# A change to a kernel

A Trainium2 kernel in raw Bass. Each change is traced through the code before it is run; then its result is given, and at the end why.

## The inputs

From the reference program:

~~~python
kernel_name = 'mk_seq_preln_d1_jaxref_r8_d16aee'
_drawn_inputs = setup_inputs
def setup_inputs(seed: int=0):
    np.random.seed(seed)
    _w = jnp.asarray
    def _L0_attn_setup():
        import jax, jax.numpy as jnp
        import numpy as np
        LN_EPS = 1e-05
        def _phi(x):
            return jax.nn.elu(x) + 1.0
        key = jax.random.key(seed)
        ks = jax.random.split(key, 5)
        B, N, D = (4, 1024, 128)
        s = 1.0 / np.sqrt(D)
        return {'H': jax.random.normal(ks[0], (B, N, D), dtype=jnp.float32), 'W_qkv': jax.random.normal(ks[1], (3 * D, D), dtype=jnp.float32) * s, 'b_qkv': jax.random.normal(ks[2], (3 * D,), dtype=jnp.float32) * 0.01, 'W_proj': jax.random.normal(ks[3], (D, D), dtype=jnp.float32) * s, 'b_proj': jax.random.normal(ks[4], (D,), dtype=jnp.float32) * 0.01, 'gamma': jnp.ones((D,), dtype=jnp.float32), 'beta': jnp.zeros((D,), dtype=jnp.float32)}
    _L0_attn_in = _L0_attn_setup()
    def _L0_ffn_setup():
        import jax, jax.numpy as jnp
        import numpy as np
        D_MODEL = 128
        HIDDEN = 512
        N_EXPERTS = 8
        TOP_K = 2
        key = jax.random.key(seed)
        k_x, k_r, k_w1, k_w2 = jax.random.split(key, 4)
        x = jax.random.normal(k_x, (2, 128, D_MODEL), dtype=jnp.float32)
        Wr = jax.random.normal(k_r, (D_MODEL, N_EXPERTS), dtype=jnp.float32) * 0.02
        W1 = jax.random.normal(k_w1, (N_EXPERTS, D_MODEL, HIDDEN), dtype=jnp.float32) * 0.02
        W2 = jax.random.normal(k_w2, (N_EXPERTS, HIDDEN, D_MODEL), dtype=jnp.float32) * 0.02
        return {'x': x, 'Wr': Wr, 'W1': W1, 'W2': W2}
    _L0_ffn_in = _L0_ffn_setup()
    _d = {'L0_attn_H': _L0_attn_in['H'], 'L0_attn_W_qkv': _L0_attn_in['W_qkv'], 'L0_attn_b_qkv': _L0_attn_in['b_qkv'], 'L0_attn_W_proj': _L0_attn_in['W_proj'], 'L0_attn_b_proj': _L0_attn_in['b_proj'], 'L0_attn_gamma': _L0_attn_in['gamma'], 'L0_attn_beta': _L0_attn_in['beta'], 'L0_ffn_Wr': _L0_ffn_in['Wr'], 'L0_ffn_W1': _L0_ffn_in['W1'], 'L0_ffn_W2': _L0_ffn_in['W2']}
    _x0 = _d['L0_attn_H']
    _d['L0_attn_H'] = jax.random.normal(jax.random.fold_in(jax.random.key(seed), 1), (16, 256, 128), dtype=_x0.dtype)
    del _x0
    return _d
def setup_inputs(seed=0):
    import zlib
    import numpy as np
    out = dict(_drawn_inputs(seed))
    spreads = {'L0_attn_gamma': (1.0, 0.2), 'L0_attn_beta': (0.0, 0.1)}
    factors = {'L0_ffn_Wr': 4.756, 'L0_ffn_W1': 4.547, 'L0_ffn_W2': 4.492}
    for name, (base, spread) in spreads.items():
        noise = np.random.default_rng([zlib.crc32(name.encode()), seed]).standard_normal(out[name].shape)
        drawn = base * np.exp(spread * noise) if base else spread * noise
        out[name] = jnp.asarray(drawn.astype(out[name].dtype))
    for name, factor in factors.items():
        out[name] = (out[name] * factor).astype(out[name].dtype)
    return out
~~~

## The kernel

This version passes the check below. Parts that the changes do not touch are left out, as marked.

~~~python
from contextlib import ExitStack
import concourse.bass as bass
from concourse import mybir
ALU = mybir.AluOpType
ACT = mybir.ActivationFunctionType
AX = mybir.AxisListType
F32 = mybir.dt.float32
F16 = mybir.dt.float16
BF16 = mybir.dt.bfloat16
I32 = mybir.dt.int32
P = 128
LN_EPS = 1e-5
DEN_MIN = 1e-6
NEG_HUGE = -3.0e38
class Item:
    def __init__(self, unroll, j, c, j_min=0):
        self.unroll, self.j, self.c = unroll, j, c
        self.n = unroll * j + c
        self.least = unroll * (j if isinstance(j, int) else j_min) + c
    def slot(self, k):
        return self.c % k
    def round(self):
        return self.j + self.c // self.unroll
    def least_round(self):
        return self.least // self.unroll
def build(nc, x, wqkv_t, b_all, wproj_t, gamma, beta, w_router, w1, w2, out):
    D = wproj_t.shape[0]
    TOK = x.shape[0] * x.shape[1] * x.shape[2] // D
    E = w_router.shape[1]
    HID = w1.shape[1] // E
    HEADS = 16
    HD = D // HEADS
    CH = HID // P
    TB = 2
    SEQ = TB * P
    NB = TOK // SEQ
    VW = D + HEADS
    UB = 4
    PT = 2 * TB
    REGION = TOK + P
    ROW = D + 4
    MEAN, RSTD, GATE, TOKEN = D, D + 1, D + 2, D + 3
    NT = TOK // P + E - 1
    UT = 6
    LAG_B, LAG_T = 8, 5
    assert D == P and NB % UB == 0 and HID % P == 0
    R = SEQ // HEADS
    assert R == HEADS == 16
    rows_dram = nc.dram_tensor("expert_rows", [E * REGION, ROW], F32, kind="Internal").ap()
    with ExitStack() as ctx:
        def sb(name, shape, dt=F32):
            return ctx.enter_context(nc.sbuf_tensor(name, shape, dt))
        def ps(name, shape):
            return ctx.enter_context(nc.psum_tensor(name, shape, F32))
        def sem(name):
            return ctx.enter_context(nc.semaphore(name))
# ... lines 57 to 75 left out
        before = sb("before", [P, P], F16)
# ... lines 77 to 90 left out
        moments = sb("moments", [P, 2, 3, TB, 2])
# ... lines 92 to 98 left out
        exp_k = sb("exp_k", [P, 2, TB, D])
        phi_q = sb("phi_q", [P, 2, SEQ])
        phi_k = sb("phi_k", [P, 2, TB, D])
        v_sb = sb("v_sb", [P, 2, TB, VW])
        kv_sb = sb("kv_sb", [P, 2, VW])
# ... lines 104 to 117 left out
        chosen = sb("chosen", [P, PT, E], F16)
# ... lines 119 to 126 left out
        pos_sel = sb("pos_sel", [P, PT, E])
# ... lines 128 to 153 left out
        sum_ps = bank[2][:, 0:VW]
        q_ps = bank[3][:, 0:SEQ]
        kv_ps = bank[4][:, :].rearrange("p (t c) -> p t c", t=TB)
        num_ps = bank[5][:, 0:TB * VW].rearrange("p (t c) -> p t c", t=TB)
        proj_ps = [bank[6 + h][:, :].rearrange("p (t k c) -> p t k c", t=TB, k=2) for h in range(2)]
        logit_ps = bank[2][:, 256:256 + PT * E].rearrange("p (t e) -> p t e", t=PT)
        rank_ps = bank[2][:, 320:320 + PT * E].rearrange("p (t e) -> p t e", t=PT)
        count_ps = bank[2][:, 384:384 + E]
        wr_mean_ps = bank[7][:, 0:E]
# ... lines 163 to 165 left out
        S = {n: sem(n) for n in (
# ... lines 167 to 169 left out
            "stats1_done", "moments1_done", "moments3_done", "eps_added", "rstd_done", "nb1_done",
            "xn_done", "xx_done", "resid_done", "xnT_in_ps", "xnT_done", "q_in_ps", "kv_in_ps",
            "expk_done", "v_done", "expq_done", "phik_done", "phiq_done", "sum_in_ps",
            "kvsum_done", "num_in_ps", "den_done", "rden_done", "attn_done", "regrouped_done",
            "attnT_in_ps", "attnT_done", "proj_in_ps", "moments2_done", "x1_done", "x1T_in_ps",
            "x1T_done", "stats3_done", "row_tail_done",
            "logits_in_ps", "logits_read", "top1_done", "is_top_done", "key_done",
            "top_key_done", "chosen_done", "rest_done", "top2_done", "diff_done", "gap_done",
            "exp_gap_done", "gate_den_done", "n_chosen_done", "ranks_in_ps", "pos_sel_done",
            "seen_done", "pos_done", "counts_in_ps", "table_step", "table_done",
            "got_n_done", "got_in_ps", "got_T_done", "w1_tile_done", "hid_in_ps", "hid_done",
# ... lines 181 to 185 left out
        X_CHUNKS = [(0, 1), (1, 2), (2, 4), (4, NB)]
        def pass_1(eng, step):
            def peeled(s):
                def at(lag):
                    return Item(UB, (s - lag) // UB, (s - lag) % UB) if 0 <= s - lag < NB else None
                step(s, at)
            first = 2 * UB
            for s in range(first):
                peeled(s)
            with eng.Fori(first // UB, NB // UB) as j:
                for u in range(UB):
                    step(u, lambda lag: Item(UB, j, u - lag, first // UB))
            for s in range(NB, NB + LAG_B):
                peeled(s)
        def pass_2(eng, step):
            def peeled(s):
                def at(lag):
                    return Item(UT, (s - lag) // UT, (s - lag) % UT) if 0 <= s - lag < NT else None
                step(at)
# ... lines 205 to 212 left out
        def pair(b):
            return UB // 2 * b.j + b.c // 2
        def span(b1, b5, b6):
            there = [k for k, b in enumerate((b1, b5, b6)) if b is not None]
            return (there[0], there[-1] + 1) if there else (0, 0)
        def u_count(b1, b5, b6):
            return next(b.n + lag for b, lag in ((b1, 1), (b5, 5), (b6, 6)) if b is not None)
        def x_tile(b, t):
            return x_sb[:, bass.ds(b.n, 1), t * D:t * D + D].rearrange("p a d -> p (a d)")
        block = ctx.enter_context(nc.Block())
        @block.sync
        def _(sp):
            def load_x(c):
                lo, hi = X_CHUNKS[c]
                sp.dma_start(x_sb[:, lo:hi, :], x[:, lo:hi, :]).then_inc(x_in[c], 16)
            load_x(0)
            sp.dma_start(wqkv[:, :], wqkv_t).then_inc(S["weights_in"], 16)
            load_x(1)
            load_x(2)
# ... lines 232 to 239 left out
            def step(at):
                t = at(0)
                if t is not None:
                    row = sp.value_load(tile_row[0:1, bass.ds(t.n, 1)], min_val=0, max_val=E * REGION - P)
                    if t.least >= UT:
                        sp.wait_ge(S["done_ready"], t.n - UT + 1)
                    sp.dma_start(got[:, t.slot(UT), :], rows_dram[bass.ds(row, P), :])\
                      .then_inc(got_in[t.slot(UT)], 16)
# ... lines 248 to 251 left out
        def _(pool):
# ... lines 253 to 274 left out
            def more_constants():
# ... lines 276 to 282 left out
                g.iota(first_key[:, :, :], pattern=[[0, PT], [-1, E]], base=E, channel_multiplier=0,
                       allow_small_or_imprecise_dtypes=True)
                g.iota(seen[:, :], pattern=[[REGION // P, E]], base=1, channel_multiplier=0,
                       allow_small_or_imprecise_dtypes=True)
                g.iota(token_no[:, :].rearrange("p (b t) -> p b t", t=TB), pattern=[[SEQ, NB], [1, TB]],
                       base=0, channel_multiplier=TB)
                g.iota(region_base[:, :], pattern=[[REGION, E]], base=P, channel_multiplier=0,
                       allow_small_or_imprecise_dtypes=True)
                g.iota(step_128[:, :, :], pattern=[[0, E], [P, TOK // P]], base=0, channel_multiplier=0,
                       allow_small_or_imprecise_dtypes=True)
                g.iota(tile_no[:, :], pattern=[[1, NT]], base=0, channel_multiplier=0,
                       allow_small_or_imprecise_dtypes=True)
                g.iota(tile_end[:, :], pattern=[[P, NT]], base=P, channel_multiplier=0,
                       allow_small_or_imprecise_dtypes=True).then_inc(S["pool_const"], 1)
            def write_padding(h):
                each = E // UB
                g.dma_start(rows_dram.rearrange("(e r) c -> r e c", e=E)[0:P, each * h:each * (h + 1)],
                            pad_rows[:, :].unsqueeze(1).to_broadcast([P, each, ROW]))\
                 .then_inc(rows_free[h], 16)
            def scatter(b, last, tile):
                g.indirect_dma_start(
                    out=rows_dram, in_=rows[:, (b.c - (not last)) % UB, tile, :],
                    out_offset=bass.IndirectOffsetOnAxis(
                        ap=pos[:, (b.c // 2) % 2, TB * last + tile:TB * last + tile + 1], axis=0),
                    in_offset=None, bounds_check=E * REGION - 1, oob_is_err=False)\
                 .then_inc(rows_free[(b.c - (not last)) % UB], 16)
            def step(u, at):
                b1, b2, b5, b6, b7, b8 = at(1), at(2), at(5), at(6), at(7), at(8)
                lo, hi = span(b1, b5, b6)
                if lo < hi:
                    pool.wait_ge(S["eps_added"], u_count(b1, b5, b6))
                    w = moments[:, u % 2, lo:hi, :, 1]
                    g.tensor_tensor(w, w, neg_half[:, lo:hi, :], ALU.pow).then_inc(S["rstd_done"], 1)
                if b1 is not None and b1.least < UB:
                    write_padding(b1.least)
                if b1 is not None and b1.least == UB:
                    more_constants()
                if b6 is not None:
                    if b6.least == 0:
                        pool.wait_ge(S["pool_const"], 5)
                    g.tensor_copy(rows[:, b6.slot(UB), :, TOKEN].bitcast(I32),
# ... lines 324 to 328 left out
                going = next(((b, last) for b, last in ((b7, 0), (b8, 1))
                              if b is not None and b.c % 2 == 1), None)
                if going:
                    if not going[1]:
# ... lines 333 to 337 left out
                if b2 is not None:
                    h = b2.slot(2)
                    if b2.least == 0:
                        pool.wait_ge(S["affine_in"], 32)
                    pool.wait_ge(S["xx_done"], b2.n + 1)
# ... lines 343 to 346 left out
            def step(at):
                t = at(5)
                if t is not None:
                    pool.wait_ge(S["done_ready"], t.n + 1)
                    pool.sem_inc(S["passed_gate"], 1)
                    g.indirect_dma_start(
                        out=out, out_offset=bass.IndirectOffsetOnAxis(
                            ap=done_token[:, t.slot(UT):t.slot(UT) + 1], axis=0),
                        in_=done[:, t.slot(UT), :], in_offset=None, bounds_check=TOK - 1, oob_is_err=False).then_inc(out_done[t.slot(UT)], 16)
            pass_2(pool, step)
        @block.tensor
        def _(pe):
            t_ = nc.tensor
            pe.wait_ge(S["pool_const"], 2)
            def step(u, at):
                b1, b2, b3, b4, b5, b6 = at(1), at(2), at(3), at(4), at(5), at(6)
                closes = b6 is not None and b6.c % 2 == 1
                n = pair(b6) if closes else None
                if b3 is not None:
                    h = b3.slot(2)
                    pe.wait_ge(S["phik_done"], b3.n + 1)
                    pe.wait_ge(S["v_done"], b3.n + 1)
                    if closes:
                        pe.wait_ge(S["logits_read"], n + 1)
                    for t in range(TB):
                        mm = t_.matmul(sum_ps, phi_k[:, h, t, :], v_sb[:, h, t, :],
                                       start=t == 0, stop=t == TB - 1)
                    mm.then_inc(S["sum_in_ps"], 1)
                if b2 is not None:
                    h = b2.slot(2)
                    if b2.least == 0:
                        pe.wait_ge(S["weights_in"], 16)
                        pe.wait_ge(S["dve_const"], 2)
                    pe.wait_ge(S["xnT_done"], b2.n + 1)
                    for t in range(TB):
                        t_.matmul(kv_ps[:, t, :], ones_b[:, 0:P], bias3[:, D:3 * D], start=True, stop=False)
                        mm = t_.matmul(kv_ps[:, t, :], xnT[:, h, P * t:P * t + P], wqkv[:, D:3 * D],
                                       start=False, stop=True)
                    mm.then_inc(S["kv_in_ps"], 1)
                if b4 is not None:
                    h = b4.slot(2)
                    pe.wait_ge(S["regrouped_done"], b4.n + 1)
                    for t in range(TB):
                        mm = t_.transpose(attnT_ps[:, P * t:P * t + P],
                                          regrouped[:, h, t, :, :].rearrange("p d r -> p (d r)"), ident[:, :])
                    mm.then_inc(S["attnT_in_ps"], 1)
                if b2 is not None:
                    h = b2.slot(2)
                    if b2.least >= 1:
                        pe.wait_ge(S["phiq_done"], b2.n)
                    t_.matmul(q_ps, bias3[:, 0:D], ones_b[:, :], start=True, stop=False)
                    t_.matmul(q_ps, wqkv[:, 0:D], xnT[:, h, :], start=False, stop=True)\
                      .then_inc(S["q_in_ps"], 1)
                if b3 is not None:
                    h = b3.slot(2)
                    pe.wait_ge(S["kvsum_done"], b3.n + 1)
                    pe.wait_ge(S["phiq_done"], b3.n + 1)
                    for t in range(TB):
                        mm = t_.matmul(num_ps[:, t, :], phi_q[:, h, P * t:P * t + P], kv_sb[:, h, :],
                                       start=True, stop=True)
                    mm.then_inc(S["num_in_ps"], 1)
                if b5 is not None:
                    pe.wait_ge(S["x1_done"], b5.n + 1)
                    if b4 is not None:
                        pe.wait_ge(S["attnT_done"], b4.n + 1)
                    for t in range(TB):
                        mm = t_.transpose(x1T_ps[:, P * t:P * t + P], rows[:, b5.slot(UB), t, 0:D], ident[:, :])
                    mm.then_inc(S["x1T_in_ps"], 1)
                if closes:
                    if b6.least == 1:
                        pe.wait_ge(S["pool_const"], 5)
                    pe.wait_ge(S["chosen_done"], n + 1)
                    if b6.least >= 2:
                        pe.wait_ge(S["seen_done"], n)
                    t_.matmul(rank_ps, ones_h[:, :], seen[:, :].unsqueeze(1).to_broadcast([P, PT, E]),
                              start=True, stop=False)
                    for t in range(PT - 1):
                        t_.matmul(rank_ps[:, t + 1:PT, :], ones_h[:, :],
                                  chosen[:, t:t + 1, :].to_broadcast([P, PT - 1 - t, E]),
                                  start=False, stop=False)
                    t_.matmul(rank_ps, before[:, :], chosen[:, :, :], start=False, stop=True)\
                      .then_inc(S["ranks_in_ps"], 1)
                if b4 is not None:
                    h = b4.slot(2)
                    pe.wait_ge(S["attnT_done"], b4.n + 1)
                    if b4.least == 0:
                        pe.wait_ge(S["proj_const"], 2)
                        pe.wait_ge(S["router_const"], 1)
                    for t in range(TB):
                        t_.matmul(proj_ps[h][:, t, :, :], ones_b[:, 0:P], bias3[:, 3 * D:5 * D],
                                  start=True, stop=False)
                        mm = t_.matmul(proj_ps[h][:, t, :, :], attnT[:, h, P * t:P * t + P], wproj2[:, :, :],
                                       start=False, stop=True)
                    mm.then_inc(S["proj_in_ps"], 1)
                if b5 is not None:
                    h = b5.slot(2)
                    pe.wait_ge(S["x1T_done"], b5.n + 1)
                    if closes:
                        pe.wait_ge(S["pos_sel_done"], n + 1)
                    for t in range(TB):
                        mm = t_.matmul(logit_ps[:, TB * h + t, :], x1T[:, h, P * t:P * t + P], wr_c[:, :],
                                       start=True, stop=True)
                    mm.then_inc(S["logits_in_ps"], 1)
                if b1 is not None:
                    h = b1.slot(2)
                    pe.wait_ge(S["xn_done"], b1.n + 1)
                    for t in range(TB):
                        mm = t_.transpose(xnT_ps[:, P * t:P * t + P], xn[:, h, t, :], ident[:, :])
                    mm.then_inc(S["xnT_in_ps"], 1)
                    if b1.least == 0:
                        pe.wait_ge(S["weights_in"], 48)
                        t_.matmul(wr_mean_ps, averaging[:, :], wr[:, :], start=True, stop=True)\
                          .then_inc(S["router_mean_in_ps"], 1)
            pass_1(pe, step)
            pe.wait_ge(S["seen_done"], NB // 2)
            pe.wait_ge(S["pos_sel_done"], NB // 2)
            t_.matmul(count_ps, ones_h[:, :], seen[:, :], start=True, stop=True).then_inc(S["counts_in_ps"], 1)
            pe.wait_ge(S["ffn_in"], 32)
            pe.wait_ge(S["table_done"], 1)
            def step(at):
                t3, t4, t5 = at(3), at(4), at(5)
                if t3 is not None:
                    h = t3.slot(2)
                    pe.wait_ge(S["got_n_done"], t3.n + 1)
                    t_.transpose(got_ps[h], got_n[:, h, :], ident[:, :]).then_inc(S["got_in_ps"], 1)
                if t4 is not None:
                    h = t4.slot(2)
                    pe.wait_ge(S["got_T_done"], t4.n + 1)
                    pe.wait_ge(S["w1_tile_done"], t4.n + 1)
                    for c in range(CH):
                        mm = t_.matmul(hid_ps[h][:, c, :], w1_tile[:, h, P * c:P * c + P], got_T[:, h, :],
                                       start=True, stop=True)
                    mm.then_inc(S["hid_in_ps"], 1)
                if t5 is not None:
                    h = t5.slot(2)
                    expert = pe.value_load(tile_expert[0:1, bass.ds(t5.n, 1)], min_val=0, max_val=E - 1)
                    pe.wait_ge(S["hid_done"], t5.n + 1)
                    if t5.least >= 2:
                        pe.wait_ge(S["done_ready"], t5.n - 1)
                    for c in range(CH):
                        mm = t_.matmul(y_ps[h], hid[:, h, c, :], w2_sb[:, bass.ds(expert * HID + P * c, P)],
                                       start=c == 0, stop=c == CH - 1)
                    mm.then_inc(S["y_in_ps"], 1)
            pass_2(pe, step)
        @block.scalar
        def _(act):
            a = nc.scalar
            act.dma_start(bias_f[0:65, 0:4 * D], b_all.partition_broadcast(65)).then_inc(S["bias_in"], 16)
            act.dma_start(gamma_b[:, :], gamma.partition_broadcast(P)).then_inc(S["affine_in"], 16)
            act.dma_start(beta_b[:, :], beta.partition_broadcast(P)).then_inc(S["affine_in"], 16)
            def step(u, at):
                b1, b2, b4, b5, b6 = at(1), at(2), at(4), at(5), at(6)
                if b2 is not None:
                    h = b2.slot(2)
                    for t in range(TB):
                        i = a.activation(xx[:, h, t, :], x_tile(b2, t), ACT.Identity,
                                         bias=nb1[:, h, t:t + 1], scale=rp1[:, h, t:t + 1])
                    i.then_inc(S["xx_done"], 1)
                if b2 is not None:
                    h = b2.slot(2)
                    act.wait_ge(S["kv_in_ps"], b2.n + 1)
                    a.copy(v_sb[:, h, :, 0:D], kv_ps[:, :, D:2 * D]).then_inc(S["v_done"], 1)
                if b4 is not None:
                    act.wait_ge(S["attnT_in_ps"], b4.n + 1)
                    a.copy(attnT[:, b4.slot(2), :], attnT_ps).then_inc(S["attnT_done"], 1)
                if b2 is not None:
                    h = b2.slot(2)
                    a.activation(exp_k[:, h, :, :], kv_ps[:, :, 0:D], ACT.Exp, bias=-1.0).then_inc(S["expk_done"], 1)
                    act.wait_ge(S["q_in_ps"], b2.n + 1)
                    a.activation(exp_q[:, h, :], q_ps, ACT.Exp, bias=-1.0).then_inc(S["expq_done"], 1)
                if b5 is not None:
                    act.wait_ge(S["x1T_in_ps"], b5.n + 1)
                    a.copy(x1T[:, b5.slot(2), :], x1T_ps).then_inc(S["x1T_done"], 1)
                if b1 is not None:
                    h = b1.slot(2)
                    act.wait_ge(S["nb1_done"], b1.n + 1)
                    for t in range(TB):
                        i = a.activation(xn[:, h, t, :], x_tile(b1, t), ACT.Identity,
                                         bias=nb1[:, h, t:t + 1], scale=moments[:, u % 2, 0, t, 1:2])
                    i.then_inc(S["xn_done"], 1)
                if b6 is not None and b6.c % 2 == 1:
                    act.wait_ge(S["gap_done"], pair(b6) + 1)
                    a.activation(exp_gap[:, :], gap[:, :], ACT.Exp).then_inc(S["exp_gap_done"], 1)
                if b4 is not None:
                    h = b4.slot(2)
                    act.wait_ge(S["proj_in_ps"], b4.n + 1)
                    for t in range(TB):
                        i = a.activation(squares[:, h, t, :], proj_ps[h][:, t, 0, :], ACT.Square, scale=D ** -0.5,
                                         accum_out=moments[:, (u + 1) % 2, 1, t, 1:2])
                    i.then_inc(S["moments2_done"], 1)
                if b1 is not None:
                    act.wait_ge(S["xnT_in_ps"], b1.n + 1)
                    a.copy(xnT[:, b1.slot(2), :], xnT_ps).then_inc(S["xnT_done"], 1)
            pass_1(act, step)
            def step(at):
                t3, t5 = at(3), at(5)
                if t5 is not None:
                    h = t5.slot(2)
                    act.wait_ge(S["hid_in_ps"], t5.n + 1)
                    a.activation(hid[:, h, :, :], hid_ps[h], ACT.Gelu).then_inc(S["hid_done"], 1)
                if t3 is not None:
                    h = t3.slot(2)
                    act.wait_ge(S["got_in_ps"], t3.n + 1)
                    a.copy(got_T[:, h, :], got_ps[h]).then_inc(S["got_T_done"], 1)
            pass_2(act, step)
        @block.vector
        def _(dve):
            v = nc.vector
            v.memset(bias3[:, :], 0.0).then_inc(S["bias_step"], 1)
            v.memset(ones_b[:, :], 1.0)
            v.memset(ones_h[:, :], 1.0)
            v.memset(v_sb[:, :, :, D:VW], 1.0)
            ROWS = slice(0, 65)
            def split_high(lo, hi, name, at_step):
                v.tensor_copy(bias_h[ROWS, lo:hi], bias_f[ROWS, lo:hi]).then_inc(S[name], 1)
                dve.wait_ge(S[name], at_step + 1)
                v.tensor_tensor(bias_r[ROWS, lo:hi], bias_f[ROWS, lo:hi], bias_h[ROWS, lo:hi], ALU.subtract)\
                 .then_inc(S[name], 1)
            def split_low(lo, hi, name, at_step, ready, by):
                dve.wait_ge(S[name], at_step + 2)
                v.tensor_copy(bias_m[64:65, lo:hi], bias_r[64:65, lo:hi]).then_inc(S[name], 1)
                v.tensor_copy(bias3[0:1, lo:hi], bias_h[0:1, lo:hi])
                dve.wait_ge(S[name], at_step + 3)
                v.tensor_tensor(bias_s[64:65, lo:hi], bias_r[64:65, lo:hi], bias_m[64:65, lo:hi], ALU.subtract)\
                 .then_inc(S[name], 1)
                v.tensor_copy(bias3[32:33, lo:hi], bias_r[32:33, lo:hi])
                dve.wait_ge(S[name], at_step + 4)
                v.tensor_copy(bias3[64:65, lo:hi], bias_s[64:65, lo:hi]).then_inc(S[ready], by)
            def prepare_biases():
                dve.wait_ge(S["bias_in"], 16)
                dve.wait_ge(S["bias_step"], 1)
                v.tensor_scalar_add(bias_f[ROWS, 0:2 * D], bias_f[ROWS, 0:2 * D], 1.0).then_inc(S["bias_step"], 1)
                dve.wait_ge(S["bias_step"], 2)
                split_high(0, 3 * D, "bias_step", 2)
            def finish_biases():
                split_low(0, 3 * D, "bias_step", 2, "dve_const", 2)
            def prepare_projection():
                dve.wait_ge(S["affine_in"], 32)
                dve.wait_ge(S["weights_in"], 48)
                v.tensor_reduce(wproj_mean[:, :], wproj[:, :], AX.X, ALU.add)
                v.tensor_reduce(bias_mean[ROWS, :], bias_f[ROWS, 3 * D:4 * D], AX.X, ALU.add).then_inc(S["proj_step"], 1)
                dve.wait_ge(S["router_mean_in_ps"], 1)
                v.tensor_tensor(wr_c[:, :], wr[:, :], wr_mean_ps, ALU.subtract).then_inc(S["router_const"], 1)
                dve.wait_ge(S["proj_step"], 1)
                v.tensor_scalar_mul(wproj_mean[:, :], wproj_mean[:, :], 1.0 / D)
                v.tensor_scalar_mul(bias_mean[ROWS, :], bias_mean[ROWS, :], 1.0 / D).then_inc(S["proj_step"], 1)
                dve.wait_ge(S["proj_step"], 2)
                v.scalar_tensor_tensor(bias_f[ROWS, 4 * D:5 * D], bias_f[ROWS, 3 * D:4 * D],
                                       bias_mean[ROWS, 0:1], gamma_b[ROWS, :], ALU.subtract, ALU.mult)
                v.tensor_scalar(bias_f[ROWS, 3 * D:4 * D], bias_f[ROWS, 3 * D:4 * D],
                                bias_mean[ROWS, 0:1], None, ALU.subtract).then_inc(S["proj_step"], 1)
                v.tensor_scalar(wproj2[:, 0, :], wproj[:, :], wproj_mean[:, 0:1], None, ALU.subtract)
                v.scalar_tensor_tensor(wproj2[:, 1, :], wproj[:, :], wproj_mean[:, 0:1], gamma_b[:, :],
                                       ALU.subtract, ALU.mult).then_inc(S["proj_const"], 1)
                dve.wait_ge(S["proj_step"], 3)
                split_high(3 * D, 5 * D, "proj_step", 3)
                split_low(3 * D, 5 * D, "proj_step", 3, "proj_const", 1)
            def stats(tag, b, out_stat, src):
                for t in range(TB):
                    i = v.bn_stats(out_stat[:, b.slot(2), t, :], src(t))
                i.then_inc(S[f"stats{tag}_done"], 1)
            def aggregate(tag, b, out_mv, stat):
                dve.wait_ge(S[f"stats{tag}_done"], b.n + 1)
                dve.sem_inc(S["passed_gate"], 1)
                for t in range(TB):
                    i = v.bn_aggr(out_mv(t), stat[:, b.slot(2), t, :])
                i.then_inc(S[f"moments{tag}_done"], 1)
            def per_expert(a):
                return a[:, :].unsqueeze(2).to_broadcast([P, PT, E])
            def step(u, at):
                b0, b1, b2, b3, b4, b5, b6 = at(0), at(1), at(2), at(3), at(4), at(5), at(6)
                closes = b6 is not None and b6.c % 2 == 1
                n = pair(b6) if closes else None
                half = (b6.c // 2) % 2 if closes else None
                if closes:
                    dve.wait_ge(S["logits_in_ps"], b6.n + 1)
                    v.tensor_copy(logits[:, :, :], logit_ps).then_inc(S["logits_read"], 1)
                if closes:
                    dve.wait_ge(S["logits_read"], n + 1)
                    v.tensor_reduce(top1[:, :], logits[:, :, :], AX.X, ALU.max).then_inc(S["top1_done"], 1)
                lo, hi = span(b1, b5, b6)
                if lo < hi:
# ... lines 629 to 635 left out
                    v.tensor_scalar_add(w, w, LN_EPS).then_inc(S["eps_added"], 1)
                if b1 is not None and b1.least == 0:
                    prepare_biases()
                if b4 is not None:
                    h = b4.slot(2)
                    dve.wait_ge(S["rden_done"], b4.n + 1)
                    v.tensor_tensor(attn[:, h, :, :].rearrange("p d (t g) -> p t g d", t=TB),
                                    num_ps[:, :, 0:D].rearrange("p t (g d) -> p t g d", g=HEADS),
                                    rden[:, h, :, :].unsqueeze(3).to_broadcast([P, TB, HEADS, HD]),
                                    ALU.mult).then_inc(S["attn_done"], 1)
                if closes:
                    dve.wait_ge(S["top1_done"], n + 1)
                    v.tensor_tensor(is_top[:, :, :], logits[:, :, :], per_expert(top1), ALU.is_equal)\
                     .then_inc(S["is_top_done"], 1)
                if b4 is not None:
                    h = b4.slot(2)
                    dve.wait_ge(S["attn_done"], b4.n + 1)
                    v.transpose(regrouped[:, h, :, :, :].rearrange("p a d r -> p d a r"),
                                attn[:, h, :, :]).then_inc(S["regrouped_done"], 1)
                if closes:
                    if b6.least == 1:
                        dve.wait_ge(S["pool_const"], 5)
                    dve.wait_ge(S["is_top_done"], n + 1)
                    v.tensor_tensor(key[:, :, :], is_top[:, :, :], first_key[:, :, :], ALU.mult)\
                     .then_inc(S["key_done"], 1)
                if b3 is not None:
                    h = b3.slot(2)
                    if b3.least == 0:
                        dve.wait_ge(S["pool_const"], 4)
                    dve.wait_ge(S["sum_in_ps"], b3.n + 1)
                    v.tensor_tensor(kv_sb[:, h, :], sum_ps, head_mask[:, :], ALU.mult)\
                     .then_inc(S["kvsum_done"], 1)
                if closes:
                    dve.wait_ge(S["key_done"], n + 1)
                    v.tensor_reduce(top_key[:, :], key[:, :, :], AX.X, ALU.max).then_inc(S["top_key_done"], 1)
                if b0 is not None:
                    if isinstance(b0.n, int):
                        for c, (first, _) in enumerate(X_CHUNKS):
                            if b0.n == first:
                                dve.wait_ge(x_in[c], 16)
                    stats(1, b0, stat1, lambda t: x_tile(b0, t))
                if closes:
                    dve.wait_ge(S["top_key_done"], n + 1)
                    v.tensor_tensor(chosen[:, :, :], key[:, :, :], per_expert(top_key), ALU.is_equal)\
                     .then_inc(S["chosen_done"], 1)
                if closes:
                    dve.wait_ge(S["chosen_done"], n + 1)
                    v.scalar_tensor_tensor(rest[:, :, :], chosen[:, :, :], NEG_HUGE, logits[:, :, :],
                                           ALU.mult, ALU.add).then_inc(S["rest_done"], 1)
                if b5 is not None:
                    dve.wait_ge(S["rstd_done"], u_count(b1, b5, b6))
                    dve.wait_ge(S["resid_done"], b5.n + 1)
                    dve.wait_ge(rows_free[b5.slot(UB)], 16 * (1 + TB * b5.round()))
                    for t in range(TB):
                        i = v.scalar_tensor_tensor(rows[:, b5.slot(UB), t, 0:D], proj_ps[b5.slot(2)][:, t, 1, :],
                                                   moments[:, u % 2, 1, t, 1:2], resid[:, b5.slot(UB), t, :],
                                                   ALU.mult, ALU.add)
                    i.then_inc(S["x1_done"], 1)
                if b3 is not None:
                    h = b3.slot(2)
                    dve.wait_ge(S["num_in_ps"], b3.n + 1)
                    v.tensor_scalar_max(den[:, h, :, :], num_ps[:, :, D:VW], DEN_MIN).then_inc(S["den_done"], 1)
                if closes:
                    dve.wait_ge(S["rest_done"], n + 1)
                    v.tensor_reduce(top2[:, :], rest[:, :, :], AX.X, ALU.max).then_inc(S["top2_done"], 1)
                if closes:
                    v.tensor_reduce(n_chosen[:, :], chosen[:, :, :].rearrange("p t e -> p e t"), AX.X, ALU.add)\
                     .then_inc(S["n_chosen_done"], 1)
                if closes:
                    dve.wait_ge(S["top2_done"], n + 1)
                    v.tensor_tensor(diff[:, :], top2[:, :], top1[:, :], ALU.subtract).then_inc(S["diff_done"], 1)
                if b0 is not None:
                    aggregate(1, b0, lambda t: moments[:, (u + 1) % 2, 0, t, :], stat1)
                if b1 is not None:
                    h = b1.slot(2)
                    dve.wait_ge(S["rstd_done"], u_count(b1, b5, b6))
                    v.scalar_tensor_tensor(nb1[:, h, :], moments[:, u % 2, 0, :, 0], -1.0,
                                           moments[:, u % 2, 0, :, 1], ALU.mult, ALU.mult)
                    v.tensor_scalar_add(rp1[:, h, :], moments[:, u % 2, 0, :, 1], 1.0).then_inc(S["nb1_done"], 1)
                    if b1.least == 0:
                        finish_biases()
                if b5 is not None:
                    dve.wait_ge(S["x1_done"], b5.n + 1)
                    stats(3, b5, stat3, lambda t: rows[:, b5.slot(UB), t, 0:D])
                if closes:
                    dve.wait_ge(S["row_tail_done"], b6.n + 1)
                    dve.wait_ge(S["diff_done"], n + 1)
                    v.tensor_tensor(gap[:, :].rearrange("p (b t) -> p b t", b=2),
                                    diff[:, :].rearrange("p (b t) -> p b t", b=2),
                                    rows[:, 2 * half:2 * half + 2, :, RSTD], ALU.mult).then_inc(S["gap_done"], 1)
                if b2 is not None:
                    h = b2.slot(2)
                    dve.wait_ge(S["expk_done"], b2.n + 1)
                    v.scalar_tensor_tensor(phi_k[:, h, :, :], exp_k[:, h, :, :], 1.0, kv_ps[:, :, 0:D],
                                           ALU.min, ALU.max).then_inc(S["phik_done"], 1)
                if b3 is not None:
                    h = b3.slot(2)
                    dve.wait_ge(S["den_done"], b3.n + 1)
                    v.reciprocal(rden[:, h, :, :], den[:, h, :, :]).then_inc(S["rden_done"], 1)
                if closes:
                    dve.wait_ge(S["ranks_in_ps"], n + 1)
                    v.tensor_tensor(pos_sel[:, :, :], rank_ps, chosen[:, :, :], ALU.mult)\
                     .then_inc(S["pos_sel_done"], 1)
                if closes:
                    dve.wait_ge(S["n_chosen_done"], n + 1)
                    v.tensor_tensor(seen[:, :], seen[:, :], n_chosen[:, :], ALU.add).then_inc(S["seen_done"], 1)
                if closes:
                    dve.wait_ge(S["pos_sel_done"], n + 1)
                    with nc.allow_low_precision("row numbers are whole and below 2^24"):
                        v.tensor_reduce(pos[:, half, :], pos_sel[:, :, :], AX.X, ALU.add)
                if closes:
                    dve.wait_ge(S["exp_gap_done"], n + 1)
                    v.tensor_scalar_add(gate_den[:, :], exp_gap[:, :], 1.0).then_inc(S["gate_den_done"], 1)
                if b2 is not None:
                    h = b2.slot(2)
                    dve.wait_ge(S["expq_done"], b2.n + 1)
                    v.scalar_tensor_tensor(phi_q[:, h, :].rearrange("p (c r) -> p r c", r=R),
                                           exp_q[:, h, :].rearrange("p (r c) -> p r c", r=R), 1.0,
                                           q_ps.rearrange("p (r c) -> p r c", r=R), ALU.min, ALU.max)\
                     .then_inc(S["phiq_done"], 1)
                if closes:
                    dve.wait_ge(S["gate_den_done"], n + 1)
                    v.reciprocal(rows[:, 2 * half:2 * half + 2, :, GATE],
                                 gate_den[:, :].rearrange("p (b t) -> p b t", b=2)).then_inc(S["pos_done"], 1)
                if b5 is not None:
                    aggregate(3, b5, lambda t: moments[:, (u + 1) % 2, 2, t, :], stat3)
                if b1 is not None and b1.least == 0:
                    prepare_projection()
            pass_1(dve, step)
            count = [0]
            def link(ins):
                count[0] += 1
                ins.then_inc(S["table_step"], 1)
                dve.wait_ge(S["table_step"], count[0])
            v.memset(reached[:, :, 0:1], 1.0)
            dve.wait_ge(S["counts_in_ps"], 1)
            link(v.tensor_tensor(n_tok[:, :], count_ps, region_base[:, :], ALU.subtract))
            link(v.tensor_tensor(over[:, :, :], n_tok[:, :].unsqueeze(2).to_broadcast([P, E, TOK // P]),
                                 step_128[:, :, :], ALU.is_gt))
            link(v.tensor_reduce(n_tiles[:, :], over[:, :, :], AX.X, ALU.add))
            link(v.tensor_tensor(tiles_m[:, :, :], n_tiles[:, :].unsqueeze(1).to_broadcast([P, E, E]),
                                 upto[:, :, :], ALU.mult))
            link(v.tensor_reduce(tiles_upto[:, :], tiles_m[:, :, :], AX.X, ALU.add))
            v.tensor_tensor(reached[:, :, 1:E + 1], tile_no[:, :].unsqueeze(2).to_broadcast([P, NT, E]),
                            tiles_upto[:, :].unsqueeze(1).to_broadcast([P, NT, E]), ALU.is_ge)
            link(v.tensor_tensor(tiles_before[:, :], tiles_upto[:, :], n_tiles[:, :], ALU.subtract))
            v.tensor_tensor(mine[:, :, :], reached[:, :, 0:E], reached[:, :, 1:E + 1], ALU.subtract)
            link(v.scalar_tensor_tensor(row_base[:, :], tiles_before[:, :], float(P), count_ps, ALU.mult, ALU.add))
            link(v.tensor_tensor(row_of[:, :, :], row_base[:, :].unsqueeze(1).to_broadcast([P, NT, E]),
                                 tile_end[:, :].unsqueeze(2).to_broadcast([P, NT, E]), ALU.subtract))
            v.tensor_reduce(passed[:, :], reached[:, :, 1:E + 1], AX.X, ALU.add)
            link(v.tensor_tensor(row_sel[:, :, :], row_of[:, :, :], mine[:, :, :], ALU.mult))
            v.tensor_scalar_min(tile_expert[:, :], passed[:, :], float(E - 1))
            with nc.allow_low_precision("row numbers are whole and below 2^24"):
                v.tensor_reduce(tile_row[:, :], row_sel[:, :, :], AX.X, ALU.add).then_inc(S["table_done"], 1)
            dve.wait_ge(S["table_done"], 1)
            dve.wait_ge(S["ffn_in"], 32)
            def step(at):
                t2, t3, t5 = at(2), at(3), at(5)
                if t3 is not None:
                    h = t3.slot(2)
                    expert = dve.value_load(tile_expert[0:1, bass.ds(t3.n, 1)], min_val=0, max_val=E - 1)
                    if t3.least >= 2:
                        dve.wait_ge(S["hid_in_ps"], t3.n - 1)
                    v.tensor_copy(w1_tile[:, h, :], w1_sb[:, bass.ds(expert * HID, HID)])\
                     .then_inc(S["w1_tile_done"], 1)
                if t2 is not None:
                    h = t2.slot(2)
                    s = t2.slot(UT)
                    dve.wait_ge(got_in[s], 16 * (t2.round() + 1))
                    if t2.least >= 2:
                        dve.wait_ge(S["got_in_ps"], t2.n - 1)
                    v.tensor_scalar(got_n[:, h, :], got[:, s, 0:D], got[:, s, MEAN:MEAN + 1],
                                    got[:, s, RSTD:RSTD + 1], ALU.subtract, ALU.mult).then_inc(S["got_n_done"], 1)
                if t5 is not None:
                    h = t5.slot(2)
                    s = t5.slot(UT)
                    dve.wait_ge(S["y_in_ps"], t5.n + 1)
                    if t5.least >= UT:
                        dve.wait_ge(out_done[s], 16 * t5.round())
                    v.tensor_copy(done_token[:, s:s + 1], got[:, s, TOKEN:TOKEN + 1].bitcast(I32))
                    v.scalar_tensor_tensor(done[:, s, :], y_ps[h], got[:, s, GATE:GATE + 1], got[:, s, 0:D],
                                           ALU.mult, ALU.add).then_inc(S["done_ready"], 1)
            pass_2(dve, step)
def kernel(L0_attn_H, L0_attn_W_qkv, L0_attn_b_qkv, L0_attn_W_proj, L0_attn_b_proj, L0_attn_gamma,
# ... lines 821 to 824 left out
    H = np.asarray(L0_attn_H)
    B, N, D = H.shape
    W1, W2 = np.asarray(L0_ffn_W1), np.asarray(L0_ffn_W2)
    E, _, HID = W1.shape
    bias = np.concatenate([np.asarray(L0_attn_b_qkv), np.asarray(L0_attn_b_proj)])
    split = (B, 16, 2, 4, 2, D)
    x = H.reshape(split).transpose(3, 2, 1, 0, 4, 5).reshape(128, B, 2 * D)
    wproj_t = np.asarray(L0_attn_W_proj).T.reshape(2, 4, 2, 8, D).transpose(3, 2, 1, 0, 4).reshape(D, D)
    arrays = {
        "x": x,
        "wqkv_t": np.asarray(L0_attn_W_qkv).T,
        "b_all": bias,
        "wproj_t": wproj_t,
        "gamma": np.asarray(L0_attn_gamma),
# ... lines 839 to 843 left out
    arrays = {k: np.ascontiguousarray(a) for k, a in arrays.items()}
    nc = bacc.Bacc("TRN2", target_bir_lowering=False, num_devices=1)
    args = [nc.dram_tensor(k, a.shape, F32, kind="ExternalInput").ap() for k, a in arrays.items()]
    args.append(nc.dram_tensor("out", [B * N, D], F32, kind="ExternalOutput").ap())
# ... lines 848 to 851 left out
~~~

## The check

Each version is built for the chip and then run in the instruction-level simulator with its race detector on. The run must end, and the outputs must be finite and agree with the reference within bounds. A version can fail by a data race, a semaphore race, a deadlock, NaN or inf, wrong values, a read of memory that it has not written, or a refusal by the build. The simulator fills memory that was never written with NaN and refuses most reads of bytes that still belong to an earlier tile.

## Change 1, to the kernel above

~~~diff
--- before.py
+++ after.py
@@ -390,6 +390,14 @@
                         mm = t_.transpose(attnT_ps[:, P * t:P * t + P],
                                           regrouped[:, h, t, :, :].rearrange("p d r -> p (d r)"), ident[:, :])
                     mm.then_inc(S["attnT_in_ps"], 1)
+                if b3 is not None:
+                    h = b3.slot(2)
+                    pe.wait_ge(S["kvsum_done"], b3.n + 1)
+                    pe.wait_ge(S["phiq_done"], b3.n + 1)
+                    for t in range(TB):
+                        mm = t_.matmul(num_ps[:, t, :], phi_q[:, h, P * t:P * t + P], kv_sb[:, h, :],
+                                       start=True, stop=True)
+                    mm.then_inc(S["num_in_ps"], 1)
                 if b2 is not None:
                     h = b2.slot(2)
                     if b2.least >= 1:
@@ -397,14 +405,6 @@
                     t_.matmul(q_ps, bias3[:, 0:D], ones_b[:, :], start=True, stop=False)
                     t_.matmul(q_ps, wqkv[:, 0:D], xnT[:, h, :], start=False, stop=True)\
                       .then_inc(S["q_in_ps"], 1)
-                if b3 is not None:
-                    h = b3.slot(2)
-                    pe.wait_ge(S["kvsum_done"], b3.n + 1)
-                    pe.wait_ge(S["phiq_done"], b3.n + 1)
-                    for t in range(TB):
-                        mm = t_.matmul(num_ps[:, t, :], phi_q[:, h, P * t:P * t + P], kv_sb[:, h, :],
-                                       start=True, stop=True)
-                    mm.then_inc(S["num_in_ps"], 1)
                 if b5 is not None:
                     pe.wait_ge(S["x1_done"], b5.n + 1)
                     if b4 is not None:
@@ -506,12 +506,12 @@
                     h = b2.slot(2)
                     act.wait_ge(S["kv_in_ps"], b2.n + 1)
                     a.copy(v_sb[:, h, :, 0:D], kv_ps[:, :, D:2 * D]).then_inc(S["v_done"], 1)
+                    a.activation(exp_k[:, h, :, :], kv_ps[:, :, 0:D], ACT.Exp, bias=-1.0).then_inc(S["expk_done"], 1)
                 if b4 is not None:
                     act.wait_ge(S["attnT_in_ps"], b4.n + 1)
                     a.copy(attnT[:, b4.slot(2), :], attnT_ps).then_inc(S["attnT_done"], 1)
                 if b2 is not None:
                     h = b2.slot(2)
-                    a.activation(exp_k[:, h, :, :], kv_ps[:, :, 0:D], ACT.Exp, bias=-1.0).then_inc(S["expk_done"], 1)
                     act.wait_ge(S["q_in_ps"], b2.n + 1)
                     a.activation(exp_q[:, h, :], q_ps, ACT.Exp, bias=-1.0).then_inc(S["expq_done"], 1)
                 if b5 is not None:
@@ -705,6 +705,8 @@
                     dve.wait_ge(S["top2_done"], n + 1)
                     v.tensor_tensor(diff[:, :], top2[:, :], top1[:, :], ALU.subtract).then_inc(S["diff_done"], 1)
                 if b0 is not None:
+                    if b0.least >= 2:
+                        dve.wait_ge(S["xn_done"], b0.n - 1)
                     aggregate(1, b0, lambda t: moments[:, (u + 1) % 2, 0, t, :], stat1)
                 if b1 is not None:
                     h = b1.slot(2)
@@ -714,9 +716,15 @@
                     v.tensor_scalar_add(rp1[:, h, :], moments[:, u % 2, 0, :, 1], 1.0).then_inc(S["nb1_done"], 1)
                     if b1.least == 0:
                         finish_biases()
+                    if b1.least == 1:
+                        prepare_projection()
                 if b5 is not None:
                     dve.wait_ge(S["x1_done"], b5.n + 1)
                     stats(3, b5, stat3, lambda t: rows[:, b5.slot(UB), t, 0:D])
+                if closes:
+                    dve.wait_ge(S["ranks_in_ps"], n + 1)
+                    v.tensor_tensor(pos_sel[:, :, :], rank_ps, chosen[:, :, :], ALU.mult)\
+                     .then_inc(S["pos_sel_done"], 1)
                 if closes:
                     dve.wait_ge(S["row_tail_done"], b6.n + 1)
                     dve.wait_ge(S["diff_done"], n + 1)
@@ -733,10 +741,6 @@
                     dve.wait_ge(S["den_done"], b3.n + 1)
                     v.reciprocal(rden[:, h, :, :], den[:, h, :, :]).then_inc(S["rden_done"], 1)
                 if closes:
-                    dve.wait_ge(S["ranks_in_ps"], n + 1)
-                    v.tensor_tensor(pos_sel[:, :, :], rank_ps, chosen[:, :, :], ALU.mult)\
-                     .then_inc(S["pos_sel_done"], 1)
-                if closes:
                     dve.wait_ge(S["n_chosen_done"], n + 1)
                     v.tensor_tensor(seen[:, :], seen[:, :], n_chosen[:, :], ALU.add).then_inc(S["seen_done"], 1)
                 if closes:
@@ -759,8 +763,6 @@
                                  gate_den[:, :].rearrange("p (b t) -> p b t", b=2)).then_inc(S["pos_done"], 1)
                 if b5 is not None:
                     aggregate(3, b5, lambda t: moments[:, (u + 1) % 2, 2, t, :], stat3)
-                if b1 is not None and b1.least == 0:
-                    prepare_projection()
             pass_1(dve, step)
             count = [0]
             def link(ins):
~~~

### Trace

1. Hunks in order.
 - PE: `num_ps` (bank 5) matmuls move ahead of the `q_ps` (bank 3) matmuls, with both waits.
 - ACT: the `exp_k` activation (reads bank 4, increments `expk_done`) moves ahead of the `attnT` copy.
 - DVE: new wait `xn_done >= b0.n - 1` before `aggregate(1, ...)`, which writes `moments[:, (u + 1) % 2, 0]`.
 - DVE: `prepare_projection()` moves from the end of step 1 to mid step 2 (`b1.least == 1`).
 - DVE: `pos_sel` (reads `rank_ps`, bank 2) moves ahead of `gap`, `phi_k` and `rden`.

2. PE hunk, step s: `num` is for block s-3. It waits `phiq_done >= s-2`, the same count that `q` (block s-2) waits for, produced in DVE step s-1. It also waits `kvsum_done >= s-2`. DVE reaches that after `sum_in_ps`, which PE increments first in the step. Before `kv_sb`, DVE waits only on its own results, constants, `logits_in_ps` of step s-1, and the partly left-out `eps_added` guard. No wait there needs `q`.

3. Can the earlier `num` write meet a read of bank 5? `attn` (block s-4) reads `num_ps`; the transpose waits `attn_done`, and PE waits `regrouped_done >= b4.n + 1` before `num`. The `den` read belongs to step s-1, and `rden` waits for `den_done` before `attn`. The accesses are ordered. The placement of `attnT_ps`, `xnT_ps` and `x1T_ps` is left out.

4. ACT hunk: `exp_k[h]` was last read by `phi_k` of block s-4. PE waits `phik_done >= s-2` for the sum before issuing `kv`, and ACT waits `kv_in_ps`. That covers both the buffer and bank 4. DVE's `phi_k` waits `expk_done`, so the two readers of bank 4 do not overlap. Does anything use `expk_done` as proof that `attnT` was copied? PE names `attnT_done` itself before `x1T` and before `proj`. Nothing printed depends on the old implication.

5. New wait: at step s, block s writes parity (s+1)%2. The earlier tenant is block s-2, read by ACT's `xn` in step s-1. Its completion makes `xn_done` s-1, exactly `b0.n - 1`. Step 2 waits for 1, step 3 for 2; in the loop the first trip has n = 8 and waits for 7. In the last trip b0 = NB-1 waits for NB-2. ACT's `xn` in step s-1 needs `nb1_done` from DVE step s-1, already issued. No cycle. This wait is what step 2 lost when the `router_mean_in_ps` wait left step 1.

6. `prepare_projection` in step 2: its waits are `affine_in` 32, `weights_in` 48 and `router_mean_in_ps` 1. PE increments the last at the end of step 1, after `xn_done` 1 and `weights_in` 48. Can PE be blocked earlier? PE step 1 holds only the b1 part, and ACT's first `xn` needs `nb1_done` from step 1. It completes.
 The consumers are `proj_const` 2 and `router_const` 1, first waited for at b4.least 0, step 4. `wr_mean_ps` is in bank 7; `proj_ps[1]` first writes there in step 5, after the `router_const` wait.
 While DVE writes `bias3` columns 3D:5D, PE reads columns 0:3D, guarded by `dve_const` from `finish_biases` in step 1. Bytes are disjoint. The loop's least b1 is 7, so the branch is emitted once, in a peeled step.

7. `pos_sel` hunk, first closing step 7 (b6 = 1, n = 0): DVE now stops at `ranks_in_ps >= 1` before `gap`, `phi_k`, `rden` and `phi_q`. PE must pass sum (`phik_done` 5, from step 6), kv (`xnT_done`, ACT step 6), attnT (`regrouped_done`, earlier on DVE), num (`kvsum_done`, earlier), q (`phiq_done` 5, step 6), x1T (`x1_done` 3, earlier; `attnT_done` 4, ACT) and ranks (`chosen_done` 1, earlier).
 ACT before its `attnT` copy waits only `kv_in_ps` and `attnT_in_ps`. Does either rest on delayed `phi_k`? No, both come from PE's front part. Later pairs add `seen_done >= n`, from two steps before. No cycle appears.

8. Data around it: `pos_sel` reads `chosen` after DVE's own `chosen_done` wait. PE's later `logits` write to bank 2 waits `pos_sel_done`, and `count_ps` waits `pos_sel_done` NB/2. The sum's bank 2 read ended before `kvsum_done`, which PE holds before ranks. The `seen` update still follows the `ranks_in_ps` wait, so PE has finished reading `seen`; the `pos` reduce still waits `pos_sel_done`.

9. `gap` is later, and ACT waits `gap_done` after `xn` only. Its `nb1_done` comes earlier on DVE. `row_tail_done` comes from Pool, in lines left out; that wait is not moved ahead of anything Pool is shown to need. On the last closing step, NB+5, b5 and b4 are None and PE goes straight to ranks.

10. Weighing: no fault found. The riskiest item is the earlier `ranks_in_ps` wait on DVE, which now holds back `phi_k`; PE's `pe.wait_ge(S["phik_done"], b3.n + 1)` asks only for the previous step. Next is the `moments` overwrite in step 2, closed by `dve.wait_ge(S["xn_done"], b0.n - 1)`. The forecast is that the check will be passed.

Verdict before the run: it passes the check (chance of passing: 90 in 100).

### Result

The version passed the check.

## Why change 1 passed

A near version failed with a data race:

~~~text
RaceCondition: Single-core race (core 0)
WRITE(moments) without proper synchronization with prior op READ(moments) which is Activation instruction #4, but this WRITE is only synchronized with Activation instructions through #0.
Prior Instruction I-2390 : ACT Activation wait:S[nb1_done]>=1 out=[dt.float32@xn_set:[[512, 128], [1, 128]]] in=[dt.float32@x_sb_set:[[4096, 128], [1, 128]], dt.float32@nb1_set:[[4, 128], [1, 1]], dt.float32@moments_set+13:[[24, 128], [1, 1]], 0] func=ActivationFunctionType.Identity 
Current Instruction I-2872 : DVE BNStatsAggregate out=[dt.float32@moments_set+12:[[24, 128], [1, 2]]] in=[dt.float32@stat1_set:[[24, 128], [1, 6]]] 
~~~

From that version to this one:

~~~diff
--- before.py
+++ after.py
@@ -706,4 +706,6 @@
                     v.tensor_tensor(diff[:, :], top2[:, :], top1[:, :], ALU.subtract).then_inc(S["diff_done"], 1)
                 if b0 is not None:
+                    if b0.least >= 2:
+                        dve.wait_ge(S["xn_done"], b0.n - 1)
                     aggregate(1, b0, lambda t: moments[:, (u + 1) % 2, 0, t, :], stat1)
                 if b1 is not None:
~~~

The easiest place to break is step 2. There block 2's `aggregate(1, b0, ...)` writes `moments` parity (2+1)%2 = 1, which ACT's `xn` for block 0 reads in step 1.

In the passing kernel, step 1 ended with `prepare_projection()`, whose `dve.wait_ge(S["router_mean_in_ps"], 1)` is met only after PE's `pe.wait_ge(S["xn_done"], b1.n + 1)`. That ordered the read before the write. The change moves the call into step 2, after the aggregate. `if b0.least >= 2: dve.wait_ge(S["xn_done"], b0.n - 1)` restores the order, waiting for 1 in step 2.

The near version lacks just those two lines. Its message names this pair: the Activation reads `moments_set+13` with `nb1_done` at 1, and the BNStatsAggregate writes `moments_set+12`, 2 elements. One parity holds 3·2·2 = 12 elements, so both lie in parity 1.

From step 3 another chain also covers it: DVE's `num_in_ps` wait before the aggregate follows PE's `xnT_done >= b2.n + 1`, which ACT signals after `xn`. The change keeps `num` behind that wait.

The deciding rule, from the message, is that an overwrite on another engine must be synchronised with the earlier read. The earlier `ranks_in_ps` wait is safe because PE's work up to the ranks needs only Pool's constants, DVE results issued before that wait, and ACT results that do not rest on later DVE work.

On a chip. No chip run of this version is shown, and a pass in the simulator leaves that open.

The trace in hindsight. The forecast was right. Step 5 decided it: it finds the ACT reader, recounts `b0.n - 1` as the exact count, and names the `router_mean_in_ps` wait that left step 1. The near version's message confirms that pair. 

Step 10 ranks the `ranks_in_ps` move above the `moments` overwrite, though the near run shows the second was the live risk. Step 5 also leaves unsaid that steps from 3 on are covered by `num_in_ps` as well. Steps 2, 3 and 9 touch left-out lines (the `eps_added` guard, the placement of `attnT_ps`, Pool's `row_tail_done`); the pass settles those doubts for the simulator only.

To carry over. When a one-time setup call with its waits moves to a later pipeline step, check which early overwrites those waits ordered by accident. Check the peeled steps separately, since the steady-state chain of waits may not exist there yet.
